# A change to a kernel

A Trainium2 kernel in Tile for eight cores. Each change is traced through the code before it is run; then its result is given, and at the end why.

## The inputs

From the reference program:

~~~python
kernel_name = 'mk_prb_d1_jaxref_r4_74f626'
~~~

The reference program's inputs, by name, type and shape, before any split over the cores:

~~~text
L0_attn_x: bfloat16 [2, 2048, 256]
L0_attn_W_in: bfloat16 [768, 256]
L0_attn_W_out: bfloat16 [256, 256]
L0_ffn_ln_w: bfloat16 [256]
L0_ffn_ln_b: bfloat16 [256]
L0_ffn_router_w: bfloat16 [256, 8]
L0_ffn_gate_w: bfloat16 [8, 256, 512]
L0_ffn_up_w: bfloat16 [8, 256, 512]
L0_ffn_down_w: bfloat16 [8, 512, 256]
L0_ffn_sh_gate: bfloat16 [256, 512]
L0_ffn_sh_up: bfloat16 [256, 512]
L0_ffn_sh_down: bfloat16 [512, 256]
~~~

## The kernel

This version passes the check below.

~~~python
import numpy as np
import ml_dtypes
from concourse import mybir
import concourse.bass as bass
from concourse.libnrt import CoreAddress
from concourse.replica_groups import get_dma_mask_from_physical, logical_to_physical_core_id
BF = mybir.dt.bfloat16
FH = mybir.dt.float16
F32 = mybir.dt.float32
I32 = mybir.dt.int32
U32 = mybir.dt.uint32
AF = mybir.ActivationFunctionType
ALU = mybir.AluOpType
AX = mybir.AxisListType
NT = 4
NE = 8
BS = 64
NOV = 7
NSLOT = (NE + NOV) * BS
R2 = float(np.sqrt(2.0))
def input_shard_spec():
    return {"L0_attn_x": ("core_a", ("core_b", "hbm"), None)}
def _consts():
    j = np.arange(6, dtype=np.float32)
    alpha = (j + 1.0) ** (-1.5)
    tail = np.flip(np.cumsum(np.flip(alpha)))
    b = np.concatenate([np.zeros(1, np.float32), tail[1:].astype(np.float32), np.zeros(5, np.float32)])
    beta = (b / b.sum()).astype(np.float64)[1:6] * np.array([1, 1, 4, 1, 4.0])
    k = np.arange(128)
    ident = np.eye(128)
    strict = (k[:, None] < k[None, :]).astype(np.float64)
    mask = np.ones((128, 256))
    mask[:, :128] = (k[:, None] <= k[None, :])
    sel = np.zeros((128, 4, 65))
    sel[:, 0, [0, 32, 64]] = 1.0 / 256
    sel[:, 1, [0, 32, 64]] = -1.0
    sel[64, 2, 64] = -1.0
    sel[32, 3, 32] = -1.0
    cb = np.concatenate([ident, sel.reshape(128, 260), strict, mask], 1).astype(ml_dtypes.bfloat16)
    rev = np.tile(np.arange(8, 0, -1.0), (128, 1))
    a = np.tile(np.arange(8) * 64.0, (128, 1))
    jthr = np.tile((np.arange(7) + 1) * 64.0, (128, 1))
    jidx = np.tile(np.arange(7) * 1.0, (128, 1))
    one8 = np.ones((128, 8))
    bet = np.tile(np.repeat(beta, 2), (128, 1))
    pcol = k[:, None] + 128.0 * np.arange(8)[None, :]
    bcol = np.zeros((128, 1))
    bcol[:80, 0] = np.repeat(beta, 16)
    betb = np.tile(np.repeat(beta, 16), (128, 1))
    ch = (k[:, None] // 16 == np.arange(8)[None, :]).astype(np.float16)
    neg1 = -np.ones((128, 1))
    cf = np.concatenate([rev, a, jthr, jidx, one8, bet, pcol, bcol, neg1, betb], 1).astype(np.float32)
    msk = np.zeros((8, 128, 8), np.float32)
    for p in range(8):
        for r in range(8):
            if r // 4 == p // 4 and r < p:
                msk[p, :, r] = 1.0
    return cb, ch, cf, msk, beta
def kernel(tc, ins, outs):
    nc = tc.nc
    out = outs[0]
    V, S, G, T = nc.vector, nc.scalar, nc.gpsimd, nc.tensor
    cb_np, ch_np, cf_np, msk_np, beta = _consts()
    cb_d = nc.inline_tensor(cb_np, "cbf")
    ch_d = nc.inline_tensor(ch_np, "cfh")
    cf_d = nc.inline_tensor(cf_np, "cff")
    msk_d = nc.inline_tensor(msk_np, "cmsk")
    groups = [list(range(8))]
    with tc.sbuf_pool(name="sb", bufs=1) as sb, \
         tc.psum_pool(name="pst", bufs=2) as pst, \
         tc.psum_pool(name="psm", bufs=4) as psm, \
         tc.psum_pool(name="psf", bufs=1) as psf, \
         tc.tile_pool(name="dr", bufs=1, space=bass.MemoryType.DRAM) as dr:
        x = sb.tile([128, NT, 256], BF, name="x")
        xin = ins["L0_attn_x"][0].rearrange("(t p) d -> p t d", p=128)
        for h in range(2):
            nc.sync.dma_start(out=x[:, 2 * h:2 * h + 2], in_=xin[:, 2 * h:2 * h + 2])
        ca_ = sb.tile([128, 388], BF, name="ca_")
        nc.scalar.dma_start(out=ca_[:], in_=cb_d[:, 0:388])
        cb = sb.tile([128, 384], BF, name="cb")
        wio = sb.tile([128, 8, 256], BF, name="wio", tag="b4k")
        nc.sync.dma_start(out=wio[:, 0:6], in_=ins["L0_attn_W_in"].rearrange("(c p) d -> p c d", p=128))
        nc.sync.dma_start(out=cb[:], in_=cb_d[:, 388:772])
        rt = sb.tile([128, 2, NE], BF, name="rt")
        lw = sb.tile([128, 2], BF, name="lw")
        lb = sb.tile([128, 2], BF, name="lb")
        nc.sync.dma_start(out=rt[:], in_=ins["L0_ffn_router_w"].rearrange("(k p) e -> p k e", p=128))
        with nc.allow_non_contiguous_dma(reason="two tiny vectors"):
            nc.sync.dma_start(out=lw[:], in_=ins["L0_ffn_ln_w"].rearrange("(k p) -> p k", p=128))
            nc.sync.dma_start(out=lb[:], in_=ins["L0_ffn_ln_b"].rearrange("(k p) -> p k", p=128))
        wbc = sb.tile([128, 256], BF, name="wbc")
        bbc = sb.tile([128, 256], BF, name="bbc")
        nc.sync.dma_start(out=wbc[:], in_=ins["L0_ffn_ln_w"][:].partition_broadcast(128))
        nc.sync.dma_start(out=bbc[:], in_=ins["L0_ffn_ln_b"][:].partition_broadcast(128))
        cf = sb.tile([128, cf_np.shape[1]], F32, name="cf")
        nc.sync.dma_start(out=cf[:], in_=cf_d[:, :])
        ch = sb.tile([128, ch_np.shape[1]], FH, name="ch")
        nc.sync.dma_start(out=ch[:], in_=ch_d[:, :])
        shg = sb.tile([128, 2, 512], BF, name="shg")
        shu = sb.tile([128, 2, 512], BF, name="shu")
        shd = sb.tile([128, 4, 256], BF, name="shd")
        nc.sync.dma_start(out=shg[:], in_=ins["L0_ffn_sh_gate"].rearrange("(k p) f -> p k f", p=128))
        nc.sync.dma_start(out=shu[:], in_=ins["L0_ffn_sh_up"].rearrange("(k p) f -> p k f", p=128))
        nc.sync.dma_start(out=shd[:], in_=ins["L0_ffn_sh_down"].rearrange("(c p) d -> p c d", p=128))
        nc.sync.dma_start(out=wio[:, 6:8], in_=ins["L0_attn_W_out"].rearrange("(c p) d -> p c d", p=128))
        pid = nc.sync.partition_id()
        msk = sb.tile([128, 8], F32, name="msk")
        nc.sync.dma_start(out=msk[:], in_=msk_d[bass.ds(pid, 1)].rearrange("a p r -> (a p) r"))
        W = sb.tile([128, NE, 3072], BF, name="W")
        for e in range(NE):
            nc.sync.dma_start(out=W[:, e, 0:1024].rearrange("p (k f) -> p k f", k=2),
                              in_=ins["L0_ffn_gate_w"][e].rearrange("(k p) f -> p k f", p=128))
            nc.sync.dma_start(out=W[:, e, 1024:2048].rearrange("p (k f) -> p k f", k=2),
                              in_=ins["L0_ffn_up_w"][e].rearrange("(k p) f -> p k f", p=128))
            nc.sync.dma_start(out=W[:, e, 2048:3072].rearrange("p (c d) -> p c d", c=4),
                              in_=ins["L0_ffn_down_w"][e].rearrange("(c p) d -> p c d", p=128))
        ident = ca_[:, 0:128]
        strict = cb[:, 0:128]
        mask = cb[:, 128:384]
        ones = cb[:, 256:384]
        selb = ca_[:, 128:388].rearrange("p (a b) -> p a b", a=4)
        cor = sb.tile([128, 2, 65], FH, name="cor")
        G.tensor_copy(cor[:], selb[:, 2:4])
        identh = sb.tile([128, 128], FH, name="identh")
        identf = sb.tile([128, 128], F32, name="identf")
        iota_ = sb.tile([128, NSLOT], FH, name="iota")
        maskh_ = sb.tile([128, 256], FH, name="maskh")
        iota = iota_[:]
        maskh = maskh_[:]
        onesh = maskh_[:, 128:256]
        o = [0]
        def take(n):
            o[0] += n
            return cf[:, o[0] - n:o[0]]
        rev, cA, jthr, jidx, one8, bet10, pcol, bcol, neg1, betb = [take(n) for n in (8, 8, 7, 7, 8, 10, 8, 1, 1, 80)]
        warm = sb.tile([128, 1], F32, name="warm")
        G.memset(warm[:], 0.0)
        S.activation(warm[:], warm[:], AF.Silu)
        mhalf = sb.tile([128, 2, NT], F32, name="mhalf")
        G.memset(mhalf[:], -0.5)
        Sf = sb.tile([128, NT, 5, 16], F32, name="Sf")
        onesf = sb.tile([128, 1], F32, name="onesf")
        G.memset(onesf[:], 1.0)
        mine = sb.tile([128, 16], F32, name="mine")
        G.memset(mine[:], 0.0)
        F4 = dict(tag="f4", bufs=11)
        wz = sb.tile([128, 512], BF, name="wz", tag="tr")
        V.memset(wz[:], 0.0)
        pf = [psf.tile([128, 2, 256], F32, name=f"pf{i}") for i in range(2)]
        scr = [a[:].rearrange("p a b -> p (a b)") for a in pf]
        def dummy(n):
            for i in range(n):
                T.matmul(scr[1], lhsT=wz[:, 0:128], rhs=wz[:], start=True, stop=True)
        ms = tc.manual_schedule(engines={mybir.EngineType.PE, mybir.EngineType.Pool, mybir.EngineType.DVE, mybir.EngineType.Activation})
        ms.__enter__()
        dummy(6)
        st = sb.tile([128, NT, 6], F32, name="st")
        mv = sb.tile([128, NT, 2], F32, name="mv")
        for t in range(NT):
            V.bn_stats(st[:, t, :], x[:, t, :])
        for t in range(NT):
            V.bn_aggr(mv[:, t, :], st[:, t, :])
        mean = mv[:, :, 0]
        var = mv[:, :, 1]
        v2 = sb.tile([128, 2, NT], F32, name="v2")
        xT = sb.tile([128, 2, 512], BF, name="xT")
        ps = pst.tile([128, 2, 512], BF, name="tp")
        for k in range(2):
            for t in range(NT):
                T.transpose(ps[:, k, t * 128:(t + 1) * 128], x[:, t, k * 128:(k + 1) * 128], ident)
        V.tensor_scalar(v2[:, 0, :], var, 1e-5, None, op0=ALU.add)
        V.tensor_copy(xT[:, 0, :], ps[:, 0, :])
        V.scalar_tensor_tensor(v2[:, 1, :], v2[:, 0, :], 1e-5, var, op0=ALU.mult, op1=ALU.add)
        V.tensor_copy(xT[:, 1, :], ps[:, 1, :])
        rs = sb.tile([128, 2, NT], F32, name="rs")
        G.tensor_tensor(rs[:, 1], v2[:, 1], mhalf[:, 1], op=ALU.pow)
        G.tensor_tensor(rs[:, 0], v2[:, 0], mhalf[:, 0], op=ALU.pow)
        rs4 = sb.tile([128, NT], F32, name="rs4")
        G.tensor_scalar(rs4[:], rs[:, 0], 0.25, None, op0=ALU.mult)
        G.iota(iota, [[1, NSLOT]], base=0, channel_multiplier=0, allow_small_or_imprecise_dtypes=True)
        G.tensor_copy(identf[:], ident)
        G.tensor_copy(identh[:], ident)
        G.tensor_copy(maskh, mask)
        WT = sb.tile([128, 2, 1024], BF, name="WT")
        for k in range(2):
            ps = pst.tile([128, 768], BF, name="tp")
            for c in (2, 3, 4, 5, 0, 1):
                T.transpose(ps[:, c * 128:(c + 1) * 128], wio[:, c, k * 128:(k + 1) * 128], ident)
            if k == 0:
                S.copy(WT[:, k, 0:768], ps[:])
            else:
                V.tensor_copy(WT[:, k, 0:768], ps[:])
        mr = sb.tile([65, 512], FH, name="mr")
        mh = sb.tile([65, 512], FH, name="mh")
        sr = sb.tile([65, 768], FH, name="sr")
        sh_ = sb.tile([65, 768], FH, name="sh_")
        pm = scr[0][0:65, :]
        def rowsum(o_, i, rhs, last):
            for k in range(2):
                T.matmul(o_, lhsT=selb[:, i], rhs=rhs(k), start=(k == 0), stop=(last and k == 1))
        rowsum(pm, 0, lambda k: xT[:, k, :], True)
        pm2_ = psm.tile([128, 512], F32, name="mm")
        pm2 = pm2_[0:65, :]
        rowsum(pm2, 0, lambda k: xT[:, k, :], False)
        S.copy(mh[:], pm)
        HI, LO = 1.0 - 1e-6, -1.0 + 1e-6
        TK = [sb.tile([128, 1024], F32, name=f"TK{p}", **F4) for p in range(5)]
        vv = sb.tile([128, NT, 256], BF, name="vv")
        wr = sb.tile([128, 2, 2, NE], F32, name="wr")
        whl = sb.tile([128, 2, 2, 2, NE], BF, name="whl")
        V.tensor_tensor(wr[:, :, 0], rt[:], lw[:].unsqueeze(2).to_broadcast([128, 2, NE]), op=ALU.mult)
        V.tensor_tensor(wr[:, :, 1], rt[:], lb[:].unsqueeze(2).to_broadcast([128, 2, NE]), op=ALU.mult)
        nf = sb.tile([128, NT, 256], BF, name="nf", tag="nf")
        def z1(t):
            V.tensor_scalar(nf[:, t, :], x[:, t, :], mv[:, t, 0:1], rs[:, 1, t:t + 1], op0=ALU.subtract, op1=ALU.mult)
        V.tensor_copy(whl[:, :, 0], wr[:])
        z1(0)
        V.tensor_tensor(whl[:, :, 1], wr[:], whl[:, :, 0], op=ALU.subtract)
        for t in (1, 2, 3):
            z1(t)
        pkv = []
        def main(t):
            ps = psm.tile([128, 512], F32, name="mm")
            pkv.append(ps)
            for k in range(2):
                T.matmul(ps[:], lhsT=xT[:, k, t * 128:(t + 1) * 128], rhs=WT[:, k, 256:768], start=(k == 0), stop=False)
        def rank3(t):
            ps = pkv[t]
            T.matmul(ps[:], lhsT=mr[:, t * 128:(t + 1) * 128], rhs=sr[:, 256:768], start=False, stop=True)
            S.activation(TK[0][:, t * 256:(t + 1) * 256], ps[:, 0:256], AF.Copy, scale=rs4[:, t:t + 1])
            S.activation(vv[:, t, :], ps[:, 256:512], AF.Copy, scale=rs[:, 0, t:t + 1])
        pw_ = scr[1][0:65, :]
        rowsum(pw_, 1, lambda k: WT[:, k, 256:768], True)
        pr = psm.tile([128, 6, 2, NE], F32, name="mm")
        for t in range(NT):
            for k in range(2):
                T.matmul(pr[:, t], lhsT=xT[:, k, t * 128:(t + 1) * 128], rhs=whl[:, k, :, 0], start=(k == 0), stop=(k == 1))
        for k in range(2):
            T.matmul(pr[:, 4:6], lhsT=ones, rhs=whl[:, k], start=(k == 0), stop=(k == 1))
        S.copy(sh_[:, 256:768], pw_)
        T.matmul(pm2, lhsT=cor[0:65, 0], rhs=mh[:], start=False, stop=True)
        S.copy(mr[:], pm2)
        rowsum(pm, 1, lambda k: WT[:, k, 256:768], False)
        T.matmul(pm, lhsT=cor[0:65, 1], rhs=sh_[:, 256:768], start=False, stop=True)
        S.copy(sr[:, 256:768], pm)
        main(0)
        main(1)
        s1c0 = sb.tile([128, 2, NE], F32, name="s1c0")
        lg = sb.tile([128, NT, NE], F32, name="lg")
        B3 = [128, NT, NE]
        mx = sb.tile([128, NT], F32, name="mx")
        sc = sb.tile([128, NT], F32, name="sc")
        eq = sb.tile([128, NT, NE], F32, name="eq")
        m2 = sb.tile([128, NT], F32, name="m2")
        oh = sb.tile([128, NT, NE], BF, name="oh")
        def nmul(w_, op, a, b):
            V.tensor_tensor(nf[:, a:b], nf[:, a:b], w_[:].unsqueeze(1).to_broadcast([128, b - a, 256]), op=op)
        V.tensor_copy(s1c0[:], pr[:, 4])
        nmul(wbc, ALU.mult, 0, 1)
        V.tensor_tensor(s1c0[:], pr[:, 5], s1c0[:], op=ALU.add)
        nmul(bbc, ALU.add, 0, 1)
        V.tensor_tensor(lg[:], mean.unsqueeze(2).to_broadcast(B3), s1c0[:, 0:1, :].to_broadcast(B3), op=ALU.mult)
        nmul(wbc, ALU.mult, 1, 2)
        V.tensor_tensor(lg[:], pr[:, 0:4, 0, :], lg[:], op=ALU.subtract)
        nmul(bbc, ALU.add, 1, 2)
        V.tensor_tensor(lg[:], pr[:, 0:4, 1, :], lg[:], op=ALU.add)
        nmul(wbc, ALU.mult, 2, 3)
        V.tensor_tensor(lg[:], lg[:], rs[:, 1, :].unsqueeze(2).to_broadcast(B3), op=ALU.mult)
        nmul(bbc, ALU.add, 2, 3)
        V.tensor_tensor(lg[:], lg[:], s1c0[:, 1:2, :].to_broadcast(B3), op=ALU.add)
        nmul(wbc, ALU.mult, 3, 4)
        V.tensor_reduce(mx[:], lg[:], axis=AX.X, op=ALU.max)
        nmul(bbc, ALU.add, 3, 4)
        V.tensor_tensor(eq[:], lg[:], mx[:].unsqueeze(2).to_broadcast(B3), op=ALU.is_equal)
        ra = sb.tile([128, 2, NT], F32, name="ra")
        V.scalar_tensor_tensor(ra[:, 0], mean, -1.0, rs[:, 0], op0=ALU.mult, op1=ALU.mult)
        V.tensor_tensor(eq[:], eq[:], rev.unsqueeze(1).to_broadcast(B3), op=ALU.mult)
        V.tensor_scalar(ra[:, 1], rs[:, 0], 1.0, None, op0=ALU.add)
        V.tensor_reduce(m2[:], eq[:], axis=AX.X, op=ALU.max)
        V.tensor_tensor(oh[:], rev.unsqueeze(1).to_broadcast(B3), m2[:].unsqueeze(2).to_broadcast(B3), op=ALU.is_equal)
        nfT = sb.tile([128, 2, 512], BF, name="nfT")
        rank3(0)
        main(2)
        rank3(1)
        ps = pst.tile([128, 2, 512], BF, name="tp")
        for k in range(2):
            for t in range(NT):
                T.transpose(ps[:, k, t * 128:(t + 1) * 128], nf[:, t, k * 128:(k + 1) * 128], ident)
        V.tensor_copy(nfT[:].rearrange("p k s -> p (k s)"), ps[:].rearrange("p k s -> p (k s)"))
        rank3(2)
        S.activation(sc[:], mx[:], AF.Tanh, scale=0.5)
        V.tensor_scalar(sc[:], sc[:], 0.5, 0.5, op0=ALU.mult, op1=ALU.add)
        main(3)
        rank3(3)
        pk = pst.tile([128, NT + 1, NE], F32, name="tp")
        for t in range(NT):
            T.matmul(pk[:, NT, :], lhsT=ones, rhs=oh[:, t, :], start=(t == 0), stop=(t == NT - 1))
        for t in range(NT):
            for t2 in range(t):
                T.matmul(pk[:, t, :], lhsT=ones, rhs=oh[:, t2, :], start=(t2 == 0), stop=False)
            T.matmul(pk[:, t, :], lhsT=strict, rhs=oh[:, t, :], start=(t == 0), stop=True)
        B7 = [128, NE, NOV]
        B78 = [128, NOV, NE]
        g7 = sb.tile([128, NE, NOV], F32, name="g7")
        g8 = sb.tile([128, NOV, NE], F32, name="g8")
        ob = sb.tile([128, NE], F32, name="ob")
        cum = sb.tile([128, NE], F32, name="cum")
        bv = sb.tile([128, NE], F32, name="bv")
        ab = sb.tile([128, NE], F32, name="ab")
        sl = sb.tile([128, NT, NE], F32, name="sl")
        slf = sb.tile([128, NT], F32, name="slf")
        slh = sb.tile([128, NT], FH, name="slh")
        slb = sb.tile([128, 512], FH, name="slb")
        eb = sb.tile([128, NOV], F32, name="eb")
        ebi = sb.tile([128, NOV], I32, name="ebi")
        ebi2 = sb.tile([128, NOV], I32, name="ebi2")
        V.tensor_scalar(TK[0][:], TK[0][:], HI, LO, op0=ALU.min, op1=ALU.max)
        V.tensor_tensor(g7[:], pk[:, NT, :].unsqueeze(2).to_broadcast(B7), jthr.unsqueeze(1).to_broadcast(B7), op=ALU.is_gt)
        V.tensor_reduce(ob[:], g7[:], axis=AX.X, op=ALU.add)
        V.tensor_tensor_scan(cum[:], one8, ob[:], 0.0, op0=ALU.mult, op1=ALU.add)
        V.tensor_tensor(bv[:], cum[:], ob[:], op=ALU.subtract)
        V.tensor_tensor(g8[:], cum[:].unsqueeze(1).to_broadcast(B78), jidx.unsqueeze(2).to_broadcast(B78), op=ALU.is_le)
        V.tensor_scalar(bv[:], bv[:], 64.0, 448.0, op0=ALU.mult, op1=ALU.add)
        V.tensor_reduce(eb[:], g8[:], axis=AX.X, op=ALU.add)
        V.tensor_tensor(ab[:], cA, bv[:], op=ALU.subtract)
        V.tensor_scalar(ebi[:], eb[:], 7.0, None, op0=ALU.min)
        V.scalar_tensor_tensor(sl[:], pk[:, 0:NT, :], 64.0, ab[:].unsqueeze(1).to_broadcast(B3), op0=ALU.is_lt, op1=ALU.mult)
        V.tensor_tensor(sl[:], pk[:, 0:NT, :], sl[:], op=ALU.add)
        sq = [sb.tile([128, 1024], F32, name=n_, **F4) for n_ in ("sqk", "w4k", "ddk")]
        hs = sb.tile([128, 4, 512], BF, name="hs", **F4)
        sg4 = []
        def shared(c):
            pg = psm.tile([128, 512], F32, name="mm")
            for k in range(2):
                T.matmul(pg[:], lhsT=shg[:, k, c * 128:(c + 1) * 128], rhs=nfT[:, k, :], start=(k == 0), stop=(k == 1))
            pu = psm.tile([128, 512], F32, name="mm")
            for k in range(2):
                T.matmul(pu[:], lhsT=shu[:, k, c * 128:(c + 1) * 128], rhs=nfT[:, k, :], start=(k == 0), stop=(k == 1))
            sg = sb.tile([128, 512], BF, name="sg", tag="sg", bufs=2)
            S.activation(sg[:], pg[:], AF.Silu)
            sg4.append((pu, sg))
        def hsm(c):
            pu, sg = sg4[c]
            V.tensor_tensor(hs[:, c, :], pu[:], sg[:], op=ALU.mult)
        P = sb.tile([128, NT, NSLOT], BF, name="P", tag="P8")
        def perm(t):
            V.tensor_scalar(P[:, t, :], iota, slf[:, t:t + 1], sc[:, t:t + 1], op0=ALU.is_equal, op1=ALU.mult)
        shared(0)
        shared(1)
        S.activation(sq[0][:], TK[0][:], AF.Square, scale=R2)
        hsm(0)
        V.tensor_tensor(sl[:], sl[:], bv[:].unsqueeze(1).to_broadcast(B3), op=ALU.add)
        hsm(1)
        V.tensor_tensor(sl[:], sl[:], oh[:], op=ALU.mult)
        shared(2)
        shared(3)
        V.tensor_scalar(TK[1][:], sq[0][:], -1.0, None, op0=ALU.add)
        V.tensor_reduce(slf[:], sl[:], axis=AX.X, op=ALU.add)
        V.tensor_copy(slh[:], slf[:])
        hsm(2)
        perm(0)
        perm(1)
        hsm(3)
        perm(2)
        perm(3)
        ps = pst.tile([128, 2, 256], BF, name="tp")
        for k in range(2):
            for c in range(2):
                T.transpose(ps[:, k, c * 128:(c + 1) * 128], wio[:, 6 + c, k * 128:(k + 1) * 128], ident)
        S.copy(WT[:, :, 768:1024], ps[:])
        TV = sb.tile([128, 5, NT, 256], BF, name="TV")
        vflat = vv[:].rearrange("p t c -> p (t c)")
        tr = sb.tile([128, 64, 8], F32, name="tr", tag="tr")
        def tv(eng, p):
            eng.tensor_tensor(TV[:, p].rearrange("p t c -> p (t c)"), TK[p][:], vflat, op=ALU.mult)
        def hsumP(p):
            k4 = TK[p][:].rearrange("p (a d) -> p a d", d=16)
            G.tensor_tensor(tr[:], k4[:, :, 0:8], k4[:, :, 8:16], op=ALU.add)
            G.tensor_tensor(tr[:, :, 0:4], tr[:, :, 0:4], tr[:, :, 4:8], op=ALU.add)
            G.tensor_tensor(tr[:, :, 0:2], tr[:, :, 0:2], tr[:, :, 2:4], op=ALU.add)
            t4 = tr[:].rearrange("p (a h) d -> p a h d", h=16)
            G.tensor_tensor(Sf[:, :, p, :], t4[:, :, :, 0], t4[:, :, :, 1], op=ALU.add)
        def hsumV(p):
            V.tensor_reduce(Sf[:, :, p, :], TK[p][:].rearrange("p (a h d) -> p a h d", h=16, d=16), axis=AX.X, op=ALU.add)
        allt = sb.tile([128, 8, 16], F32, name="allt")
        exch = tc.collective(replica_groups=groups, shared_outs=[allt[:]], sems=1)
        cc = exch.__enter__()
        tv(G, 0)
        hsumP(0)
        tv(G, 1)
        hsumP(1)
        def f4(n_, dt=F32):
            return sb.tile([128, 1024], dt, name=n_, **F4)
        TQ = [f4("TQ0"), f4("TQ1"), None, None, None]
        sqq = [f4("sqq"), f4("w4q"), None]
        TQ[2] = f4("TQ2")
        sqq[2] = f4("ddq")
        TQ[3] = f4("TQ3")
        TQ[4] = f4("TQ4")
        TL = [f4(f"TL{p}", FH) for p in range(5)]
        TH = [sb.tile([128, 1024], FH, name=f"TH{p}", tag="th", bufs=5) for p in range(5)]
        pq_ = scr[1][0:65, 0:256]
        rowsum(pq_, 1, lambda k: WT[:, k, 0:256], True)
        pq2 = scr[0][0:65, 0:256]
        rowsum(pq2, 1, lambda k: WT[:, k, 0:256], False)
        S.copy(sh_[:, 0:256], pq_)
        prs = psm.tile([128, 512], F32, name="mm")
        for t in range(NT):
            T.matmul(prs[:, t * 128:(t + 1) * 128], lhsT=rs4[:, t:t + 1].to_broadcast([128, 128]), rhs=identf, start=True, stop=True)
        rbc = sb.tile([128, 512], F32, name="rbc")
        S.copy(rbc[:], prs[:])
        T.matmul(pq2, lhsT=cor[0:65, 1], rhs=sh_[:, 0:256], start=False, stop=True)
        S.copy(sr[:, 0:256], pq2)
        pqs = []
        for h in range(2):
            ps = psm.tile([128, 512], F32, name="mm")
            pqs.append(ps)
            hsl = slice(h * 128, (h + 1) * 128)
            for k in range(2):
                T.matmul(ps[:], lhsT=WT[:, k, hsl], rhs=xT[:, k, :], start=(k == 0), stop=False)
        V.scalar_tensor_tensor(TK[2][:], TK[1][:], -0.5, TK[0][:], op0=ALU.add, op1=ALU.mult)
        for h in range(2):
            hsl = slice(h * 128, (h + 1) * 128)
            T.matmul(pqs[h][:], lhsT=sr[:, hsl], rhs=mr[:], start=False, stop=True)
            V.tensor_tensor(TQ[0][:, h * 512:(h + 1) * 512], pqs[h][:], rbc[:], op=ALU.mult)
        S.activation(sq[1][:], TK[1][:], AF.Square, scale=R2)
        S.activation(TK[3][:], sq[1][:], AF.Identity, bias=neg1, scale=1.0)
        tv(G, 2)
        tv(G, 3)
        V.scalar_tensor_tensor(sq[2][:], sq[1][:], -0.5, TK[1][:], op0=ALU.add, op1=ALU.subtract)
        V.tensor_scalar(TQ[0][:], TQ[0][:], HI, LO, op0=ALU.min, op1=ALU.max)
        V.tensor_tensor(TK[4][:], sq[2][:], TK[0][:], op=ALU.mult)
        tv(V, 4)
        xsT = sb.tile([128, 2, NSLOT], BF, name="xsT")
        for c0, c1 in ((0, 512), (512, NSLOT)):
            for k in range(2):
                ps = psm.tile([128, c1 - c0], F32, name="mm")
                for t in range(NT):
                    T.matmul(ps[:], lhsT=nf[:, t, k * 128:(k + 1) * 128], rhs=P[:, t, c0:c1], start=(t == 0), stop=(t == NT - 1))
                S.copy(xsT[:, k, c0:c1], ps[:])
        psl = pst.tile([128, 512], F32, name="tp")
        for t in range(NT):
            T.matmul(psl[:, t * 128:(t + 1) * 128], lhsT=slh[:, t:t + 1].to_broadcast([128, 128]), rhs=identh[:], start=True, stop=True)
        S.copy(slb[:], psl[:])
        for t in range(NT):
            for c in range(4):
                T.matmul(pf[t // 2][:, t % 2, :], lhsT=hs[:, c, t * 128:(t + 1) * 128], rhs=shd[:, c, :], start=(c == 0 and t % 2 == 0), stop=False)
        def wov(j):
            w_ = sb.tile([128, 3072], BF, name="wov", tag="wov", bufs=3)[:] if j < 3 else W[:, j - 3, :]
            er = nc.sync.value_load((ebi if j < 3 else ebi2)[0:1, j:j + 1], min_val=0, max_val=7)
            nc.sync.dma_start(out=w_[:, 0:1024].rearrange("p (k f) -> p k f", k=2),
                              in_=ins["L0_ffn_gate_w"][bass.ds(er, 1)].rearrange("a (k p) f -> p (a k) f", p=128))
            nc.sync.dma_start(out=w_[:, 1024:2048].rearrange("p (k f) -> p k f", k=2),
                              in_=ins["L0_ffn_up_w"][bass.ds(er, 1)].rearrange("a (k p) f -> p (a k) f", p=128))
            nc.sync.dma_start(out=w_[:, 2048:3072].rearrange("p (c d) -> p c d", c=4),
                              in_=ins["L0_ffn_down_w"][bass.ds(er, 1)].rearrange("a (c p) d -> p (a c) d", p=128))
            return w_
        wo_ = [wov(j) for j in range(3)]
        def wgt(b, o_, n_):
            if b < NE:
                return W[:, b, o_:o_ + n_]
            return wo_[b - NE][:, o_:o_ + n_]
        def gu(i):
            blks = [2 * i, 2 * i + 1] if i < 7 else [14]
            nb = len(blks)
            pg = psm.tile([128, 2, 4, BS], F32, name="mm")
            pu = psm.tile([128, 2, 4, BS], F32, name="mm")
            for pp, off in ((pg, 0), (pu, 1024)):
                for j, b in enumerate(blks):
                    for c in range(4):
                        for k in range(2):
                            T.matmul(pp[:, j, c, :], lhsT=wgt(b, off + k * 512 + c * 128, 128), rhs=xsT[:, k, b * BS:(b + 1) * BS], start=(k == 0), stop=(k == 1))
            sg = sb.tile([128, 2, 4, BS], BF, name="sgr", tag="sg", bufs=2)
            hb = sb.tile([128, 2, 4, BS], BF, name="hb", bufs=2)
            S.activation(sg[:, 0:nb], pg[:, 0:nb], AF.Silu)
            V.tensor_tensor(hb[:, 0:nb], pu[:, 0:nb], sg[:, 0:nb], op=ALU.mult)
            return i, blks, hb
        ysl = []
        PT = sb.tile([128, 8, 512], BF, name="PT", tag="P8")
        def mkpt(*ii):
            for i in ii:
                V.tensor_scalar(PT[:, i, :], slb[:], pcol[:, i:i + 1], None, op0=ALU.is_equal)
        def comb(i):
            n_ = 128 if i < 7 else 64
            for t in range(NT):
                T.matmul(pf[t // 2][:, t % 2, :], lhsT=PT[0:n_, i, t * 128:(t + 1) * 128], rhs=ysl[i][0:n_, :], start=False, stop=False)
        def down(a):
            i, blks, hb = a
            nb = len(blks)
            py = psm.tile([128, 256], F32, name="mm")
            for c in range(4):
                for j, b in enumerate(blks):
                    T.matmul(py[j * 64:(j + 1) * 64, :], lhsT=hb[:, j, c, :], rhs=wgt(b, 2048 + c * 256, 256), start=(c == 0), stop=(c == 3))
            ys = sb.tile([128, 256], BF, name="ys", bufs=5)
            S.copy(ys[0:64 * nb, :], py[0:64 * nb, :])
            ysl.append(ys)
        base = sb.tile([128, NT, 256], F32, name="base", tag="b4k")
        def bas(t):
            S.activation(base[:, t, :], x[:, t, :], AF.Identity, scale=ra[:, 1, t:t + 1], bias=ra[:, 0, t:t + 1])
        SH = sb.tile([128, NT, 80], FH, name="SH")
        SL = sb.tile([128, NT, 80], FH, name="SL")
        Sb = sb.tile([128, NT, 80], F32, name="Sb")
        hsumV(2)
        hsumP(3)
        b0 = gu(0)
        hsumV(4)
        bas(0)
        bas(1)
        S.activation(sqq[0][:], TQ[0][:], AF.Square, scale=R2)
        b1 = gu(1)
        down(b0)
        S.copy(TH[0][:], TQ[0][:])
        G.tensor_tensor(Sb[:], Sf[:].rearrange("p t a b -> p t (a b)"), betb.unsqueeze(1).to_broadcast([128, NT, 80]), op=ALU.mult)
        G.tensor_copy(SH[:], Sb[:])
        G.tensor_tensor(SL[:], Sb[:], SH[:], op=ALU.subtract)
        V.tensor_copy(ebi2[:], ebi[:])
        b2 = gu(2)
        down(b1)
        bas(2)
        bas(3)
        V.tensor_scalar(TQ[1][:], sqq[0][:], -1.0, None, op0=ALU.add)
        S.activation(sqq[1][:], TQ[1][:], AF.Square, scale=R2)
        carB = sb.tile([128, 16], F32, name="carB")
        tot = psm.tile([128, 32], F32, name="mm")
        for c0, t0 in ((0, 0), (16, 2)):
            for p in range(5):
                for h in range(2):
                    j = c0 + p * 2 + h
                    for t in (0, 1):
                        T.matmul(tot[:, j:j + 1], lhsT=TV[:, p, t0 + t, h * 128:(h + 1) * 128], rhs=ones[:, 0:1], start=(t == 0), stop=(t == 1))
        for t in range(NT):
            T.matmul(tot[0:80, 26:27], lhsT=Sf[:, t].rearrange("p a b -> p (a b)"), rhs=onesf[:], start=(t == 0), stop=(t == NT - 1))
        totA = sb.tile([128, 10], F32, name="totA")
        V.tensor_copy(totA[:], tot[:, 0:10])
        V.tensor_tensor(mine[:, 0:10], tot[:, 16:26], totA[:], op=ALU.add)
        V.tensor_copy(mine[0:80, 10:11], tot[0:80, 26:27])
        V.tensor_tensor(carB[:, 0:10], totA[:], bet10, op=ALU.mult)
        (recv,) = cc.sems
        inc = cc.remote_dma_broadcast_einops(allt[:], mine[:], remote_sem=recv, repeat="R p f -> S p R f")
        cc.wait_inc(recv, inc, acquire=[allt[:]])
        exch.__exit__(None, None, None)
        wo_ += [wov(j) for j in range(3, 7)]
        V.scalar_tensor_tensor(TQ[2][:], TQ[1][:], -0.5, TQ[0][:], op0=ALU.add, op1=ALU.mult)
        b3 = gu(3)
        S.copy(TH[1][:], TQ[1][:])
        G.tensor_tensor(TL[0][:], TQ[0][:], TH[0][:], op=ALU.subtract)
        G.tensor_tensor(TL[1][:], TQ[1][:], TH[1][:], op=ALU.subtract)
        V.scalar_tensor_tensor(sqq[2][:], sqq[1][:], -0.5, TQ[1][:], op0=ALU.add, op1=ALU.subtract)
        down(b2)
        ksc = sb.tile([128, NT, 80], F32, name="ksc", **F4)
        psk = pst.tile([128, NT, 80], F32, name="tp")
        for s_ in (SH, SL):
            T.matmul(psk[:], lhsT=maskh[:, 0:128], rhs=s_[:], start=(s_ is SH), stop=False)
            for t in range(NT - 1):
                T.matmul(psk[:, t + 1:NT, :], lhsT=onesh, rhs=s_[:, t:t + 1, :].to_broadcast([128, NT - 1 - t, 80]), start=False, stop=False)
        cm = sb.tile([128, 16, 8], F32, name="cm")
        V.tensor_tensor(cm[:], allt[:].rearrange("p r f -> p f r"), msk[:].unsqueeze(1).to_broadcast([128, 16, 8]), op=ALU.mult)
        car = sb.tile([128, 16], F32, name="car")
        V.tensor_reduce(car[:], cm[:], axis=AX.X, op=ALU.add)
        V.tensor_tensor(car[:, 0:10], car[:, 0:10], bet10, op=ALU.mult)
        V.tensor_tensor(carB[:, 0:10], carB[:, 0:10], car[:, 0:10], op=ALU.add)
        V.tensor_tensor(car[:, 10:11], car[:, 10:11], bcol, op=ALU.mult)
        cdh = sb.tile([128, 1], FH, name="cdh")
        cdl = sb.tile([128, 1], FH, name="cdl")
        V.tensor_copy(cdh[:], car[:, 10:11])
        V.tensor_tensor(cdl[:], car[:, 10:11], cdh[:], op=ALU.subtract)
        b4 = gu(4)
        S.copy(TH[2][:], TQ[2][:])
        G.tensor_tensor(TL[2][:], TQ[2][:], TH[2][:], op=ALU.subtract)
        S.activation(TQ[3][:], sqq[1][:], AF.Identity, bias=neg1, scale=1.0)
        down(b3)
        for c_ in (cdh, cdl):
            T.matmul(psk[:], lhsT=c_[0:80, :].to_broadcast([80, 128]), rhs=identh[0:80, 0:80].unsqueeze(1).to_broadcast([80, NT, 80]), start=False, stop=(c_ is cdl))
        psq = pst.tile([128, NT, 5, 16], F32, name="tp")
        def qsum(p):
            for t in range(NT):
                for h in range(2):
                    for Tq in (TH, TL):
                        T.matmul(psq[:, t, p, h * 8:h * 8 + 8], lhsT=Tq[p][:, h * 512 + t * 128:h * 512 + t * 128 + 128], rhs=ch[:], start=(Tq is TH), stop=(Tq is TL))
        accs = [None, None]
        pend, pacc, bprod = [], [], []
        def accB(a, b):
            if a == 0:
                accs[1] = psm.tile([128, 2, 256], F32, name="mm")
            for p in range(a, b):
                T.matmul(accs[1][:], lhsT=ident, rhs=bprod[p][:], start=(p == 0), stop=(p == 4))
        def numer(p, hf):
            t0 = 2 * hf
            ca = carB if hf else car
            pc = psm.tile([128, 2, 256], F32, name="mm")
            for h in range(2):
                hsl = slice(h * 128, (h + 1) * 128)
                T.matmul(pc[:, h, :], lhsT=TV[:, p, t0, hsl], rhs=mask[:, 0:256], start=True, stop=False)
                T.matmul(pc[:, h, 128:256], lhsT=TV[:, p, t0 + 1, hsl], rhs=mask[:, 0:128], start=False, stop=True)
            cs = sb.tile([128, 2, 256], BF, name="cs", bufs=3)
            for h in range(2):
                j = p * 2 + h
                S.activation(cs[:, h, :], pc[:, h, :], AF.Identity, bias=ca[:, j:j + 1], scale=float(beta[p]))
            pend.append((p, hf, cs))
            if len(pend) > 1:
                flush()
        def addup():
            while pacc:
                hf, pr_ = pacc.pop(0)
                na = sb.tile([128, 2, 256], BF, name="acc", bufs=2)
                V.tensor_tensor(na[:], accs[hf][:], pr_[:], op=ALU.add)
                accs[hf] = na
        def flush():
            p, hf, cs = pend.pop(0)
            pr_ = sb.tile([128, 2, 256], BF, name="prod", bufs=4)
            (G if hf and p < 4 else V).tensor_tensor(pr_[:], TH[p][:].rearrange("p (h s) -> p h s", h=2)[:, :, hf * 256:hf * 256 + 256], cs[:], op=ALU.mult)
            addup()
            if hf:
                bprod.append(pr_)
            elif p == 0:
                accs[hf] = pr_
            else:
                pacc.append((hf, pr_))
        def prb(hf):
            pb = pst.tile([128, 2, 256], F32, name="tp")
            for h in range(2):
                for t in range(2):
                    T.matmul(pb[:, h, t * 128:(t + 1) * 128], lhsT=rdx[:, 2 * hf + t, h * 8:(h + 1) * 8, :].rearrange("p a b -> p (a b)"), rhs=ident, start=True, stop=True)
            return pb
        def norm(hf, pb):
            oT = sb.tile([128, 2, 256], BF, name="oT", bufs=2)
            V.tensor_tensor(oT[:], accs[hf][:], pb[:], op=ALU.mult)
            return oT
        def proj(hf, oT, dst):
            for t in range(2):
                for h in range(2):
                    T.matmul(pf[hf][:, t, :], lhsT=oT[:, h, t * 128:(t + 1) * 128], rhs=WT[:, h, 768:1024], start=False, stop=(h == 1 and t == 1))
            for t in range(2):
                V.tensor_tensor(dst[:, 2 * hf + t, :], pf[hf][:, t, :], base[:, 2 * hf + t, :], op=ALU.add)
        numer(0, 0)
        V.tensor_tensor(TQ[4][:], sqq[2][:], TQ[0][:], op=ALU.mult)
        V.tensor_copy(TH[3][:], TQ[3][:])
        G.tensor_tensor(TL[3][:], TQ[3][:], TH[3][:], op=ALU.subtract)
        b5 = gu(5)
        numer(1, 0)
        down(b4)
        V.tensor_copy(TH[4][:], TQ[4][:])
        G.tensor_tensor(TL[4][:], TQ[4][:], TH[4][:], op=ALU.subtract)
        S.copy(ksc[:], psk[:])
        numer(2, 0)
        mkpt(0, 1)
        qsum(0)
        numer(3, 0)
        down(b5)
        qsum(1)
        comb(0)
        mkpt(2, 3)
        numer(4, 0)
        comb(1)
        b6 = gu(6)
        comb(2)
        numer(0, 1)
        qsum(2)
        mkpt(4, 5)
        comb(3)
        down(b6)
        numer(1, 1)
        mkpt(6, 7)
        qsum(3)
        b7 = gu(7)
        comb(4)
        comb(5)
        qsum(4)
        dpr = sb.tile([128, NT, 5, 16], F32, name="dpr", **F4)
        rd = sb.tile([128, NT, 16], F32, name="rd")
        V.tensor_tensor(dpr[:], psq[:], ksc[:].rearrange("p t (a b) -> p t a b", a=5), op=ALU.mult)
        V.tensor_reduce(rd[:], dpr[:].rearrange("p t a b -> p t b a"), axis=AX.X, op=ALU.add)
        V.tensor_scalar(rd[:], rd[:], 1e-7, None, op0=ALU.add)
        V.reciprocal(rd[:], rd[:])
        rdx = sb.tile([128, NT, 16, 16], BF, name="rdx", **F4)
        V.tensor_copy(rdx[:], rd[:].unsqueeze(3).to_broadcast([128, NT, 16, 16]))
        down(b7)
        comb(6)
        numer(2, 1)
        pbA = prb(0)
        oTA = norm(0, pbA)
        pbB = prb(1)
        rdB = sb.tile([128, 2, 256], BF, name="rdB", tag="rbc")
        fin = sb.tile([128, NT, 256], BF, name="fin", tag="nf")
        comb(7)
        proj(0, oTA, fin)
        numer(3, 1)
        S.copy(rdB[:], pbB[:])
        accB(0, 2)
        numer(4, 1)
        accB(2, 4)
        flush()
        accB(4, 5)
        oTB = norm(1, rdB)
        proj(1, oTB, fin)
        every = [sb.tile([128, 8, 256], BF, name=f"every{t}", **F4) for t in range(NT)]
        ov = out.rearrange("b s d -> (b s) d").rearrange("(r t p) d -> t p r d", r=8, p=128)
        with tc.collective(replica_groups=groups, shared_outs=[e_[:] for e_ in every], sems=NT) as cc:
            for arm in tc.SwitchCoreId([mybir.EngineType.Pool, mybir.EngineType.SP], n=128):
                rank = arm.logical % 8
                phys = [logical_to_physical_core_id(arm.logical - rank + r, arm.node_id_4) for r in range(8)]
                masks = [get_dma_mask_from_physical(phys[r], phys[0]) for r in range(8)]
                root = CoreAddress.from_physical(phys[0])
                if rank == 0:
                    cc.wait_entry_barrier(synchronizes=[])
                for t in range(NT):
                    if rank == 0:
                        cc.wait_inc(cc.sems[t], sum(m.bit_count() for m in masks[1:]), acquire=[every[t][:]])
                        nc.sync.dma_start(out=ov[t][:, 0], in_=fin[:, t])
                        nc.sync.dma_start(out=ov[t][:, 1:8], in_=every[t][:, 1:8])
                    else:
                        cc.remote_dma(every[t][:, rank], fin[:, t], remote_sem=cc.sems[t], pid=root.pnc, routing_id=root.rid,
                                      dma_engine_mask=masks[rank])
        ms.__exit__(None, None, None)
~~~

## The check

Each version is built for the chip and then run in the instruction-level simulator with its race detector on. The run must end, and the outputs must be finite and agree with the reference within bounds. A version can fail by a data race, a semaphore race, a deadlock, NaN or inf, wrong values, a read of memory that it has not written, or a refusal by the build. The simulator fills memory that was never written with NaN and refuses most reads of bytes that still belong to an earlier tile. Tile gives a tile its slot at its first write; tiles of one tag take their slots in the order in which the code first writes them, while other ready work may be reordered; a deadlock over slots is found when the kernel is built. The race detector takes semaphore waits and drains, with what follows from them, as order. Queue order serves between TensorE's matmuls and transposes, except in the row-tile case below; on another engine it does not order a compute instruction's write after an earlier compute instruction's read, whatever the distance. It also counts as data races, when nothing orders them, two engines on one PSUM bank and 32-partition quadrant, reads included; two matmuls from different row tiles of one tiling mode into one bank and quadrant; and two Pool instructions in which different Q7 cores both read or both write the same 16 partitions, the cores being counted from each operand's start partition. A wait on an engine's compute instruction covers its earlier compute instructions. Most reads of SBUF or PSUM bytes last written under another tensor's name are refused, padding included.

## Change 1, to the kernel above

~~~diff
--- before.py
+++ after.py
@@ -480,9 +480,9 @@
         def mkpt(*ii):
             for i in ii:
                 V.tensor_scalar(PT[:, i, :], slb[:], pcol[:, i:i + 1], None, op0=ALU.is_equal)
-        def comb(i):
+        def comb(i, ts=range(NT)):
             n_ = 128 if i < 7 else 64
-            for t in range(NT):
+            for t in ts:
                 T.matmul(pf[t // 2][:, t % 2, :], lhsT=PT[0:n_, i, t * 128:(t + 1) * 128], rhs=ysl[i][0:n_, :], start=False, stop=False)
         def down(a):
             i, blks, hb = a
@@ -491,7 +491,7 @@
             for c in range(4):
                 for j, b in enumerate(blks):
                     T.matmul(py[j * 64:(j + 1) * 64, :], lhsT=hb[:, j, c, :], rhs=wgt(b, 2048 + c * 256, 256), start=(c == 0), stop=(c == 3))
-            ys = sb.tile([128, 256], BF, name="ys", bufs=5)
+            ys = sb.tile([128, 256], BF, name="ys", bufs=7)
             S.copy(ys[0:64 * nb, :], py[0:64 * nb, :])
             ysl.append(ys)
         base = sb.tile([128, NT, 256], F32, name="base", tag="b4k")
@@ -499,7 +499,7 @@
             S.activation(base[:, t, :], x[:, t, :], AF.Identity, scale=ra[:, 1, t:t + 1], bias=ra[:, 0, t:t + 1])
         SH = sb.tile([128, NT, 80], FH, name="SH")
         SL = sb.tile([128, NT, 80], FH, name="SL")
-        Sb = sb.tile([128, NT, 80], F32, name="Sb")
+        Sb = sb.tile([128, NT, 80], F32, name="Sb", tag="tr")
         hsumV(2)
         hsumP(3)
         b0 = gu(0)
@@ -513,13 +513,6 @@
         G.tensor_tensor(Sb[:], Sf[:].rearrange("p t a b -> p t (a b)"), betb.unsqueeze(1).to_broadcast([128, NT, 80]), op=ALU.mult)
         G.tensor_copy(SH[:], Sb[:])
         G.tensor_tensor(SL[:], Sb[:], SH[:], op=ALU.subtract)
-        V.tensor_copy(ebi2[:], ebi[:])
-        b2 = gu(2)
-        down(b1)
-        bas(2)
-        bas(3)
-        V.tensor_scalar(TQ[1][:], sqq[0][:], -1.0, None, op0=ALU.add)
-        S.activation(sqq[1][:], TQ[1][:], AF.Square, scale=R2)
         carB = sb.tile([128, 16], F32, name="carB")
         tot = psm.tile([128, 32], F32, name="mm")
         for c0, t0 in ((0, 0), (16, 2)):
@@ -535,11 +528,18 @@
         V.tensor_tensor(mine[:, 0:10], tot[:, 16:26], totA[:], op=ALU.add)
         V.tensor_copy(mine[0:80, 10:11], tot[0:80, 26:27])
         V.tensor_tensor(carB[:, 0:10], totA[:], bet10, op=ALU.mult)
+        V.tensor_copy(ebi2[:], ebi[:])
         (recv,) = cc.sems
         inc = cc.remote_dma_broadcast_einops(allt[:], mine[:], remote_sem=recv, repeat="R p f -> S p R f")
         cc.wait_inc(recv, inc, acquire=[allt[:]])
         exch.__exit__(None, None, None)
+        b2 = gu(2)
+        down(b1)
         wo_ += [wov(j) for j in range(3, 7)]
+        bas(2)
+        bas(3)
+        V.tensor_scalar(TQ[1][:], sqq[0][:], -1.0, None, op0=ALU.add)
+        S.activation(sqq[1][:], TQ[1][:], AF.Square, scale=R2)
         V.scalar_tensor_tensor(TQ[2][:], TQ[1][:], -0.5, TQ[0][:], op0=ALU.add, op1=ALU.mult)
         b3 = gu(3)
         S.copy(TH[1][:], TQ[1][:])
@@ -569,8 +569,6 @@
         G.tensor_tensor(TL[2][:], TQ[2][:], TH[2][:], op=ALU.subtract)
         S.activation(TQ[3][:], sqq[1][:], AF.Identity, bias=neg1, scale=1.0)
         down(b3)
-        for c_ in (cdh, cdl):
-            T.matmul(psk[:], lhsT=c_[0:80, :].to_broadcast([80, 128]), rhs=identh[0:80, 0:80].unsqueeze(1).to_broadcast([80, NT, 80]), start=False, stop=(c_ is cdl))
         psq = pst.tile([128, NT, 5, 16], F32, name="tp")
         def qsum(p):
             for t in range(NT):
@@ -608,7 +606,7 @@
         def flush():
             p, hf, cs = pend.pop(0)
             pr_ = sb.tile([128, 2, 256], BF, name="prod", bufs=4)
-            (G if hf and p < 4 else V).tensor_tensor(pr_[:], TH[p][:].rearrange("p (h s) -> p h s", h=2)[:, :, hf * 256:hf * 256 + 256], cs[:], op=ALU.mult)
+            (G if hf and p < 3 else V).tensor_tensor(pr_[:], TH[p][:].rearrange("p (h s) -> p h s", h=2)[:, :, hf * 256:hf * 256 + 256], cs[:], op=ALU.mult)
             addup()
             if hf:
                 bprod.append(pr_)
@@ -641,6 +639,8 @@
         down(b4)
         V.tensor_copy(TH[4][:], TQ[4][:])
         G.tensor_tensor(TL[4][:], TQ[4][:], TH[4][:], op=ALU.subtract)
+        for c_ in (cdh, cdl):
+            T.matmul(psk[:], lhsT=c_[0:80, :].to_broadcast([80, 128]), rhs=identh[0:80, 0:80].unsqueeze(1).to_broadcast([80, NT, 80]), start=False, stop=(c_ is cdl))
         S.copy(ksc[:], psk[:])
         numer(2, 0)
         mkpt(0, 1)
@@ -648,23 +648,12 @@
         numer(3, 0)
         down(b5)
         qsum(1)
-        comb(0)
+        numer(4, 0)
         mkpt(2, 3)
-        numer(4, 0)
-        comb(1)
+        qsum(2)
         b6 = gu(6)
-        comb(2)
         numer(0, 1)
-        qsum(2)
-        mkpt(4, 5)
-        comb(3)
-        down(b6)
-        numer(1, 1)
-        mkpt(6, 7)
         qsum(3)
-        b7 = gu(7)
-        comb(4)
-        comb(5)
         qsum(4)
         dpr = sb.tile([128, NT, 5, 16], F32, name="dpr", **F4)
         rd = sb.tile([128, NT, 16], F32, name="rd")
@@ -674,23 +663,31 @@
         V.reciprocal(rd[:], rd[:])
         rdx = sb.tile([128, NT, 16, 16], BF, name="rdx", **F4)
         V.tensor_copy(rdx[:], rd[:].unsqueeze(3).to_broadcast([128, NT, 16, 16]))
+        numer(1, 1)
+        down(b6)
+        comb(0)
+        comb(1)
+        b7 = gu(7)
+        numer(2, 1)
+        mkpt(4, 5, 6, 7)
+        comb(2)
+        comb(3)
         down(b7)
-        comb(6)
-        numer(2, 1)
+        numer(3, 1)
         pbA = prb(0)
         oTA = norm(0, pbA)
         pbB = prb(1)
         rdB = sb.tile([128, 2, 256], BF, name="rdB", tag="rbc")
         fin = sb.tile([128, NT, 256], BF, name="fin", tag="nf")
-        comb(7)
+        numer(4, 1)
+        S.copy(rdB[:], pbB[:])
+        for i in range(4, 8):
+            comb(i, (0, 1))
         proj(0, oTA, fin)
-        numer(3, 1)
-        S.copy(rdB[:], pbB[:])
-        accB(0, 2)
-        numer(4, 1)
-        accB(2, 4)
         flush()
-        accB(4, 5)
+        for i in range(4, 8):
+            comb(i, (2, 3))
+        accB(0, 5)
         oTB = norm(1, rdB)
         proj(1, oTB, fin)
         every = [sb.tile([128, 8, 256], BF, name=f"every{t}", **F4) for t in range(NT)]
~~~

### Trace

1. The hunks, in order.
- `comb(i, ts=range(NT))`: selects which of the four `pf` column blocks are accumulated (banks `pf0`, `pf1`).
- `ys` goes from `bufs=5` to `bufs=7`.
- `Sb` takes `tag="tr"`, shared with `wz` and `tr`.
- The `tot`/`mine` block and the exchange move ahead of `gu(2)`, `down(b1)`, `bas(2)`, `bas(3)`, `TQ[1]` and `sqq[1]`. The `ebi2` copy sits after `carB`; `wov(3..6)` follows `down(b1)`.
- The `cdh`/`cdl` matmuls into `psk` move to just before `S.copy(ksc[:], psk[:])`.
- `flush` sends `p == 3` of half 1 to V instead of G.
- The `numer`, `qsum`, `gu`, `down`, `comb`, `mkpt` sequence is reordered, with `qsum(2..4)` and the `rdx` chain earlier.
- In the tail, `comb(4..7)` is split by half, and `accB(0, 2)`, `(2, 4)`, `(4, 5)` become `accB(0, 5)` after the last `flush()`.

2. `comb` coverage. Each half of `pf` needs i = 0..7 before `proj`. `comb(0)` to `comb(3)` cover t = 0..3. `comb(i, (0, 1))` for i = 4..7 precedes `proj(0, oTA, fin)`, and `comb(i, (2, 3))` precedes `proj(1, oTB, fin)`. No pair is missing or doubled. All carry `start=False`, so no bits are cleared; the only start is in the `hs` matmuls.

3. Bank question: V reads `pf[0]` in `proj(0)` while PE runs `comb(i, (2, 3))`. Those write `pf[1]`, since t // 2 = 1. A `[2, 256]` F32 tile is 2 KiB, a whole bank, so the banks differ. `comb(7)` has K = 64 at row 0; its neighbours use K = 128, and no second 64-row tile starts at another row. Closed.

4. `ys` slots. First writes run through `down(b0)` to `down(b6)`: seven tiles, seven slots. The eighth, in `down(b7)`, needs `ys[0]` released; its only readers are in `comb(0)`, printed earlier. `comb(7)` reads rows 0..63, which `S.copy(ys[0:64 * nb, :], ...)` writes for nb = 1. Closed.

5. `PT`. `mkpt(0, 1)`, `mkpt(2, 3)` and `mkpt(4, 5, 6, 7)` each come before the `comb` calls that read those indices. `P`, the earlier `P8` tile, was last read in the `xsT` matmuls, long before.

6. Space: `ys` adds 2 × 512 = 1024 bytes per partition. `Sb` gives back its own 4 × 80 × 4 = 1280 bytes and fits under `tr`'s 64 × 8 × 4 = 2048. Net shrinkage.

7. `Sb` in slot `tr`. The `sb.tile` call precedes `hsumP(3)`, which still uses the old tile. The slot is given at first write, `G.tensor_tensor(Sb[:], Sf...)`, printed after `hsumP(3)`. Is that Pool write ordered after the last Pool read of `tr`? That read is in the instruction writing `Sf[:, :, 3, :]`, and the `Sb` instruction reads that result. The required wait on that producer also covers earlier Pool work. `Sb` is fully written before `SH` reads it. Closed by the read of `Sf`.

8. Exchange block. `tot` needs all `TV` and `Sf`; `tv(V, 4)`, `hsumV(2)`, `hsumP(3)` and `hsumV(4)` are all printed earlier. The `mm` order becomes pg1, pu1, py0, tot, pg2, pu2, py1. `tot` is read by V in `totA`, `mine`, none of which waits on `gu(2)`. `mine` columns 11..15 still come from the memset. `allt` is read in `cm` after `cc.wait_inc(recv, inc, acquire=[allt[:]])`.

9. `wov(3..6)` overwrites `W[:, 0]` to `W[:, 3]`. Their readers as experts are blocks 0..3: `gu(0)`, `gu(1)`, `down(b0)`, `down(b1)`. `down(b1)` is printed before `wo_ += ...`, so Tile sees a write after those reads. `ebi2` is copied before. Readers of the new contents are `gu(5)` onward: block 11 is `wo_[3]`. Closed.

10. `TQ[1]` and `sqq[1]` move later but remain before `TQ[2]`, `TH[1]` and `TL[1]`. The `f4` first-write order stays `sqq0, TQ1, sqq1, TQ2`. `bas` reads persistent tiles.

11. `psk`. The group opened with `maskh` remains open longer. The `tp` tag has two slots; `psq` is first written in `qsum(0)`, after the `ksc` copy, so nothing else enters `psk`'s bank. The `cdh`/`cdl` matmuls precede `S.copy(ksc[:], psk[:])`. `cdh` and `cdl` are single tiles never rewritten. Closed.

12. `qsum(3)`, `qsum(4)` need `TL[3]`, `TL[4]`, written on G right after their `TH` copies. `dpr` follows all five and `ksc`. `prb(0)` and `prb(1)` then take `psk`'s and `psq`'s slots, `rdx` being written first. `hb` has two slots: b5 is consumed by `down(b5)` before `gu(6)`, and b6 before `gu(7)`.

13. `flush` on V for p = 3: operands `TH[3]`, `cs`, `prod` are all SBUF, legal on V. `cs` has three slots and at most two are pending.

14. `prod` has four slots. Half-0 products are consumed by `addup`; the last, p = 4, is appended in `numer(0, 1)` and added in `numer(1, 1)`, ahead of `norm(0, pbA)`. Half-1 products 0..3 then hold all four slots until `accB`. The fifth is first written in the bare `flush()`, printed before `accB(0, 5)`. Is this a slot deadlock?

15. The fifth write, on V, waits for the release of product 0, whose only reader is the p = 0 matmul in `accB`. Before it PE has `comb(4..7)` and `proj(0)`, whose inputs are `PT`, `ys`, `oTA` and `WT`, none dependent on product 4. The p = 0 matmul needs product 0 (from G), `ident` and an `mm` slot; the preceding `pc` and `py` tiles are freed by ACT. ACT's work there, `cs` and `rdB`, does not need product 4 either. Thus PE runs p = 0, the slot frees, V writes product 4, and the p = 4 matmul follows.

16. Does the builder permit a release printed after the write? Under the manual schedule the engines named keep their own order; a strictly global order would block. The kernel before the change already needs the same thing: with `bufs=5`, `down(b5)` writes a sixth `ys` before `comb(0)` frees the first, and that builds. The situation is identical in kind: a non-PE write waiting on a later-printed PE read. No cycle.

17. `accs[1]` is allocated once at a = 0, with start at p = 0 and stop at p = 4, then read by `norm(1, rdB)`. `rdB` is copied after `numer(4, 1)`, before that. `fin`, `every` and the final collective are unchanged.

18. Weighing: no new unordered access, unwritten read or lost contribution appears. The riskiest place is the fifth `prod` on four slots, closed by `T.matmul(accs[1][:], lhsT=ident, rhs=bprod[p][:], ...)` at p = 0, which depends on nothing V still has to do. The forecast is a pass, with a slot deadlock as the residual risk.

Verdict before the run: it passes the check (chance of passing: 85 in 100).

### Result

The version passed the check.

## Why change 1 passed

A near version deadlocked:

~~~text
concourse.bass_interp.DeadlockException: Deadlock detected!
Tile ys_1122 (needed by I-1123, InstTensorCopy from kernel.py::495) is waiting for a slot of tag 'ys' (without tag= or offset=, a tile's tag is its name) of pool 'sb' (bufs=5); all of that tag's slots are held by ys_1066, ys_709, ys_816, ys_922, ys_995.
Tile mm_1208 (needed by I-1209, InstMatmult from kernel.py::591) is waiting for a slot of tag 'mm' (without tag= or offset=, a tile's tag is its name) of pool 'psm' (bufs=4); all of that tag's slots are held by mm_1113, mm_1140, mm_1170, mm_1171.
If the tiles on a line above must be live at the same time, raise bufs= for their tag or give some of them another tag.
[cut]
~~~

From that version to this one:

~~~diff
--- before.py
+++ after.py
@@ -492,5 +492,5 @@
                 for j, b in enumerate(blks):
                     T.matmul(py[j * 64:(j + 1) * 64, :], lhsT=hb[:, j, c, :], rhs=wgt(b, 2048 + c * 256, 256), start=(c == 0), stop=(c == 3))
-            ys = sb.tile([128, 256], BF, name="ys", bufs=5)
+            ys = sb.tile([128, 256], BF, name="ys", bufs=7)
             S.copy(ys[0:64 * nb, :], py[0:64 * nb, :])
             ysl.append(ys)
@@ -500,5 +500,5 @@
         SH = sb.tile([128, NT, 80], FH, name="SH")
         SL = sb.tile([128, NT, 80], FH, name="SL")
-        Sb = sb.tile([128, NT, 80], F32, name="Sb")
+        Sb = sb.tile([128, NT, 80], F32, name="Sb", tag="tr")
         hsumV(2)
         hsumP(3)
~~~

The easiest place to break is the `ys` tag. `comb(0)`, the first reader of `ysl[0]`, now stands after `down(b6)`, so seven `ys` tiles (from `down(b0)` to `down(b6)`) are written before any is released. `bufs=7` covers exactly these; the eighth, in `down(b7)`, follows `comb(0)` to `comb(3)`.

The near version has `bufs=5`. Its five held tiles are likely those of `down(b0)` to `down(b4)`, and ys_1122 is the one that `S.copy(ys[0:64 * nb, :], ...)` in `down(b5)` needs. That copy blocks the ScalarE queue. The later `cs` activations and the Silu of `gu(6)` wait behind it, so the `mm` slots stay held: likely mm_1113 by `py` of `down(b5)`, mm_1140 by `numer(4, 0)`, mm_1170 and mm_1171 by `gu(6)`. mm_1208, likely `pc` of `numer(0, 1)`, then stops TensorE before it reaches `comb(0)`.

The kernel before the change also had five slots and a sixth write in `down(b5)`. There only `qsum(1)` stood between it and `comb(0)`, and neither takes an `mm` slot. The rule comes from the message and the code: a write that waits for a slot must not hold up the instruction that frees it.

On a chip. No chip run of this version is shown, and a pass in the simulator leaves that open.

The trace in hindsight. The forecast was right. Step 4 decided it: seven first writes, seven slots, and the eighth after `comb(0)`, recounted and correct. Step 18 ranked the fifth `prod` as riskiest; the near version shows that `ys` was the tag that had already failed. Steps 14 to 16 treat `prod` soundly: its fifth write blocks VectorE, while TensorE reaches the p = 0 matmul without that write. Step 16 rested partly on a guess about the builder, supported by the earlier kernel's sixth `ys` on five slots; the pass settles it for this code. The pass also settles, within the simulator, the doubt over `Sb` in `tr` from step 7.

To carry over. When the reader that frees a rotating tile is moved later, count the tiles first written before it. If they exceed the slots, check whether the blocked writer's queue also frees PSUM slots that the reader's engine needs on its way there.
